# A change to a kernel

A Trainium2 kernel in raw Bass. Each change is traced through the code before it is run; then its result is given, and at the end why.

## The inputs

From the reference program:

~~~python
kernel_name = 'mk_perceiver_d1_seqx_r4_7b1e54'
~~~

The reference program's inputs, by name, type and shape:

~~~text
x: float32 [32, 32, 256]
ctx_1024: float32 [32, 257, 256]
mask_1x1xSxS2_ik1: int32 [1, 1, 32, 257]
L0_xattn_Wq: float32 [256, 256]
L0_xattn_bq: float32 [256]
L0_xattn_Wk: float32 [256, 256]
L0_xattn_bk: float32 [256]
L0_xattn_Wv: float32 [256, 256]
L0_xattn_bv: float32 [256]
L0_xattn_Wo: float32 [256, 256]
L0_xattn_bo: float32 [256]
L0_attn_W_Q: float32 [256, 256]
L0_attn_W_K: float32 [256, 256]
L0_attn_W_V: float32 [256, 256]
L0_attn_W_O: float32 [256, 256]
L0_ffn_router_w: float32 [256, 8]
L0_ffn_w0_kernel: float32 [8, 256, 1368]
L0_ffn_w1_kernel: float32 [8, 256, 1368]
L0_ffn_wo_kernel: float32 [8, 1368, 256]
~~~

## The kernel

This version passes the check below. Parts that the changes do not touch are left out, as marked.

~~~python
from contextlib import ExitStack
import concourse.bass as bass
from concourse import mybir
F32 = mybir.dt.float32
F32R = mybir.dt.float32r
I32 = mybir.dt.int32
ALU = mybir.AluOpType
ACT = mybir.ActivationFunctionType
X = mybir.AxisListType.X
P = 128
B, S, D = 32, 32, 256
SC = 257
NH, DH = 16, 16
KH = D // P
BT = P // S
TT = B // BT
HG = P // S
G = NH // HG
E, CAP = 8, 32
HF = 1368
HT = -(-HF // P)
SL = TT * CAP
WF = 3
SP_ = SL // P
EPS = 1e-5
RW, RH = 4, 3
EQ = 4
NT = EQ * HT
MASKED = -1e20
NC_ = 128 + 128 + 16 + 8 + 8 + 32 + 4 + 8 + 8 + 256
def constants():
# ... lines 32 to 34 left out
    before = (p[:, None] < p[None, :])
# ... lines 36 to 46 left out
    return table
def build(nc, x, ctx_in, mask, weights, xbq, xbk, xbv, xbo, router, w0, w1, wo, table, out):
    with ExitStack() as stack:
        program(nc, stack, x, ctx_in, mask, weights, xbq, xbk, xbv, xbo, router, w0, w1, wo, table, out)
def program(nc, stack, x, ctx_in, mask, weights, xbq, xbk, xbv, xbo, router, w0, w1, wo, table, out):
    def sb(name, shape, dt=F32, scope=stack):
        return scope.enter_context(nc.sbuf_tensor(name, shape, dt))
    def f(ap):
        return ap.bitcast(F32)
    tab = sb("tab", [P, NC_])
    at = [0]
    def column(n):
        at[0] += n
        return tab[:, at[0] - n:at[0]]
    ident, before = column(P), column(P)
# ... lines 62 to 65 left out
    WT_hi = sb("WT_hi", [P, 8, KH, D], F32R)
    WT_lo = sb("WT_lo", [P, 8, KH, D], F32R)
    x_sb = sb("x_sb", [P, TT, D])
# ... lines 69 to 71 left out
    VL_all = sb("VL_all", [P, TT, D], scope=crossed)
# ... lines 73 to 76 left out
    bo_row = sb("bo_row", [P, D])
    router_sb = sb("router_sb", [P, KH, E])
    C_all = sb("C_all", [P, TT, E * CAP])
# ... lines 80 to 82 left out
    mask_i = sb("mask_i", [P, SC], I32, early)
    mask_add = sb("mask_add", [P, SC], scope=early)
    QT = sb("QT", [P, KH, TT * P], scope=early)
    KLT = sb("KLT", [P, KH, B], scope=early)
    ctx_raw = sb("ctx_raw", [P, 4, KH, D], scope=early)
    prep = ExitStack()
    bias_raw = sb("bias_raw", [3 * KH, P], scope=prep)
    xn = sb("xn", [P, TT, D], scope=prep)
    bn = sb("bn", [P, TT, 6], scope=prep)
    mv = sb("mv", [P, TT, 2], scope=prep)
    rstd = sb("rstd", [P, TT], scope=prep)
    xnT_hi = sb("xnT_hi", [P, KH, TT * P], F32R, prep)
    xnT_lo = sb("xnT_lo", [P, KH, TT * P], F32R, prep)
    last_raw = sb("last_raw", [B, D], scope=prep)
    lastT_hi = sb("lastT_hi", [P, KH, B, S], F32R, prep)
    lastT_lo = sb("lastT_lo", [P, KH, B, S], F32R, prep)
    w_raw = sb("w_raw", [P, 8, KH, D], scope=prep)
    prep.close()
    ctxT_hi = sb("ctxT_hi", [P, 2, KH, 2 * P], F32R, early)
    ctxT_lo = sb("ctxT_lo", [P, 2, KH, 2 * P], F32R, early)
    KT = sb("KT", [P, 2, KH, SC + 1], scope=early)
    V = sb("V", [P, 4, 2, D], scope=early)
    Qb = sb("Qb", [P, 2, KH, HG, S], scope=early)
    Sc = sb("Sc", [P, 2, G, SC + 1], scope=early)
    Pr = sb("Pr", [P, 2, G, SC + 1], scope=early)
    nmax = sb("nmax", [P, 2, G], scope=early)
    PT = sb("PT", [P, 2, 2, G, P], scope=early)
    rinv = sb("rinv", [P, NH], scope=early)
    Ot = sb("Ot", [P, D], scope=early)
    OT_hi, OT_lo = sb("OT_hi", [P, KH, P], F32R, early), sb("OT_lo", [P, KH, P], F32R, early)
    ln_bn = {w: sb("ln_bn" + w, [P, 6], scope=early) for w in "bc"}
    ln_mv = {w: sb("ln_mv" + w, [P, 2], scope=early) for w in "bc"}
    ln_r = {w: sb("ln_r" + w, [P, 1], scope=early) for w in "bc"}
    y1, y2 = sb("y1", [P, D], scope=early), sb("y2", [P, D], scope=early)
    yT_hi, yT_lo = sb("yT_hi", [P, KH, P], F32R, early), sb("yT_lo", [P, KH, P], F32R, early)
    qk_s = sb("qk_s", [P, 2 * NH, DH], scope=early)
    qk = sb("qk", [P, 2 * D], scope=early)
    Vs = sb("Vs", [P, 2, NH, DH + 1], scope=early)
    kT = sb("kT", [P, KH, P], scope=early)
    qTb = sb("qTb", [P, KH, BT, HG, S], scope=early)
    sc2 = sb("sc2", [P, 2, 2, BT, S], scope=early)
    pr2 = sb("pr2", [P, 2, 2, BT, S], scope=early)
    mx2, inv2 = (sb(n, [P, NH], scope=early) for n in ("mx2", "inv2"))
    PTd = sb("PTd", [P, G, HG, BT, S], scope=early)
    O2 = sb("O2", [P, D], scope=early)
    O2T_hi, O2T_lo = sb("O2T_hi", [P, KH, P], F32R, early), sb("O2T_lo", [P, KH, P], F32R, early)
# ... lines 129 to 144 left out
    CT = sb("CT", [P, TT, 2, P])
    act = sb("act", [P, RH, SL])
    W2_hi, W2_lo = sb("W2_hi", [P, RW, D], F32R), sb("W2_lo", [P, RW, D], F32R)
    hid = sb("hid", [P, RH, SL])
    hid_hi, hid_lo = sb("hid_hi", [P, RW, SL], F32R), sb("hid_lo", [P, RW, SL], F32R)
    Y = sb("Y", [P, TT, 2, D])
    fin = sb("fin", [P, 4, D])
    bank = stack.enter_context(nc.psum_tensor("bank", [P, 8, 512], F32))
    bk = [bank[:, i, :] for i in range(8)]
    names = """const_in x_in bias_in bo_in last_in w_made w_hi w_lo router_in mask_in xbo_done
        ones_set maskb_set ln1_stats ln1_var ln1_rstd ln1_done
        first_made first_act first_dve
        ctx_turned ctx_hi ctx_lo k_made v_made k_ready kl_ready v_ready qb_ready s_made s_read
        p_ready sums_ready pt_made pt0_ready pt1_ready o_made o_read stats_moved
        a_inv a_last a_add a_norm a_oT_made a_oT_hi a_oT_lo a_wo_made a_x1
        b_bn b_mv b_var b_r b_y b_yT_made b_yT_hi b_yT_lo b_qk_made b_v_made b_cos b_sin b_rope b_v
        b_qkT_made b_kT b_qT b_s0_made b_s_made b_scaled b_max b_shift b_exp b_inv b_pT_made b_pT_act b_pT_dve b_o_made b_o
        b_oT_made b_oT_hi b_oT_lo b_wo_made b_x2
        c_bn c_mv c_var c_r c_y c_yT_made c_yT c_logits_made c_lg c_rounded c_kept r_dve r_shifted r_exp r_chosen r_pos_made r_slots r_first r_both r_disp
        r_x_made r_x_kept diag_zero
        split_act split_dve split_pool h_made gelu_done h_done hhi_done hlo_done y_made
        y_read_act y_read_dve ct_made ct_read comb_made fin_done out_done hi2 turns_ve turns_po""".split()
    sm = {n: stack.enter_context(nc.semaphore(n)) for n in names}
    w_in = [stack.enter_context(nc.semaphore(f"w_in{i}")) for i in range(8)]
    ctx_in_sem = [stack.enter_context(nc.semaphore(f"ctx_in{i}")) for i in range(4)]
    CH = [(0, 4), (4, 8), (8, HT)]
    raw_in = [stack.enter_context(nc.semaphore(f"raw_in{i}")) for i in range(len(CH))]
    def width(t):
        return min(P, HF - t * P)
    def product3(pe, dst, a_hi, a_lo, b_hi, b_lo, first, last):
        pe.matmul(dst, a_hi, b_lo, start=first, stop=False)
        pe.matmul(dst, a_lo, b_hi, start=False, stop=False)
        return pe.matmul(dst, a_hi, b_hi, start=False, stop=last)
    slots = [("bias", 0)] + [("w", i) for i in range(WF)] + [("lastT", 0), ("kl", 0)] + [("vl", c) for c in range(4)]
    slots += [("xT", c) for c in range(4)] + [("q", c) for c in range(4)]
    by_dve = [k in ("w", "xT", "lastT") for k, _ in slots]
    def free_slot(eng, n):
        if n >= 8:
            eng.wait_ge(sm["first_act"], n - 7)
            if any(by_dve[:n - 7]):
                eng.wait_ge(sm["first_dve"], sum(by_dve[:n - 7]))
    NS = len(slots)
    RAW_DMAS = [3, 3, 4]
    def split_ready(eng, e, t):
        for c, (t0, t1) in enumerate(CH):
            if t == t0:
                eng.wait_ge(raw_in[c], 16 * RAW_DMAS[c] * (e + 1))
    def exists(n, count):
        return not isinstance(n, int) or 0 <= n < count
    def beyond(n, least):
        return not isinstance(n, int) or n >= least
    def one(n):
        return slice(n, n + 1) if isinstance(n, int) else bass.ds(n, 1)
    def tile_of(array, t):
        return array[:, one(t), :].rearrange("p a n -> p (a n)")
    def halves(ap):
        return ap.rearrange("p (k n) -> p k n", k=KH)
    def front(t):
        return bk[1] if isinstance(t, int) and t == TT - 1 else bk[2]
    def back(t):
        return bk[5] if isinstance(t, int) and t == TT - 1 else bk[6]
    def values_of(t):
        return Vs[:, int(isinstance(t, int) and t == TT - 1)]
    BATCHES = [(0, TT - 2), (TT - 2, TT)]
    def late_weights(j, u):
        return {0: (3, 4), 1: (5, 6), 2: (7,)}.get(u, ()) if isinstance(j, int) and j == 0 else ()
    def pipeline(step):
        def run(eng):
            for j in range(3):
                step(j)
            with eng.Fori(3, TT - 1) as j:
                step(j)
            step(TT - 1)
        return run
    def wait_freed(eng, name, half_, n, ring):
        eng.wait_ge(sm[name], NT * half_ + max(n - ring + 1, 0) + 1)
    def done(half_, n):
        return NT * half_ + n + 2
    block_ = stack.enter_context(nc.Block())
    @block_.sync
    def _(sp):
        def load_weight(i):
            sp.dma_start(w_raw[:, i, :, :], weights[i].rearrange("(o p) n -> p o n", p=P)).then_inc(w_in[i], 16)
        sp.dma_start(tab[:, :], table).then_inc(sm["const_in"], 16)
        for i in range(WF):
            load_weight(i)
        sp.dma_start(last_raw[:, :], ctx_in[:, SC - 1, :]).then_inc(sm["last_in"], 16)
        for i, vec in enumerate((xbq, xbk, xbv)):
            sp.dma_start(bias_raw[KH * i:KH * i + KH, :], vec.rearrange("(k p) -> k p", p=P)).then_inc(sm["bias_in"], 16)
        sp.dma_start(x_sb[:, :, :], x.rearrange("(j b) s d -> (b s) j d", b=BT)).then_inc(sm["x_in"], 16)
        sp.dma_start(bo_row[:, :], xbo.rearrange("(a n) -> a n", a=1).broadcast_to([P, D])).then_inc(sm["bo_in"], 16)
        for h in range(HG):
            sp.dma_start(mask_i[h * S:(h + 1) * S, :], mask[0, 0]).then_inc(sm["mask_in"], 16)
        def load_ctx(j, first):
            for u in range(4):
                b = 4 * j + u
                if not first:
                    sp.wait_ge(sm["ctx_turned"], b - 3)
                src = ctx_in[bass.ds(b, 1), 0:2 * P, :] if not isinstance(b, int) else ctx_in[b:b + 1, 0:2 * P, :]
                sp.dma_start(ctx_raw[:, u, :, :], src.rearrange("a (t p) d -> p (a t) d", p=P)).then_inc(ctx_in_sem[u], 16)
        load_ctx(0, True)
        for i in range(WF, 8):
            load_weight(i)
        sp.dma_start(router_sb[:, :, :], router.rearrange("(k p) e -> p k e", p=P)).then_inc(sm["router_in"], 16)
        with sp.Fori(1, TT) as j:
            load_ctx(j, False)
        def load_expert(e, first):
            for c, (t0, t1) in enumerate(CH):
                if not first:
                    for s in ("split_act", "split_dve", "split_pool"):
                        sp.wait_ge(sm[s], HT * (e - 1) + t1 + 1)
                a, z = t0 * P, min(t1 * P, HF)
                for n, w in enumerate((w0, w1)):
                    src = w[bass.ds(e, 1), :, a:z] if not first else w[e:e + 1, :, a:z]
                    sp.dma_start(raw01[:, n, :, a:z], src.rearrange("a (k p) n -> p (a k) n", p=P)).then_inc(raw_in[c], 16)
                full = z // P * P
                src = wo[bass.ds(e, 1), a:full, :] if not first else wo[e:e + 1, a:full, :]
                sp.dma_start(raw2[:, t0:full // P, :], src.rearrange("a (t p) n -> p (a t) n", p=P)).then_inc(raw_in[c], 16)
                if full < z:
                    src = wo[bass.ds(e, 1), full:z, :] if not first else wo[e:e + 1, full:z, :]
                    sp.dma_start(raw2[0:z - full, HT - 1, :], src.rearrange("a p n -> p (a n)")).then_inc(raw_in[c], 16)
        sp.wait_ge(sm["o_read"], B)
        sp.wait_ge(sm["stats_moved"], B)
        load_expert(0, True)
        with sp.Fori(1, E) as e:
            load_expert(e, False)
        sp.wait_ge(raw_in[0], 16 * RAW_DMAS[0] * E)
        sp.sem_inc(raw_in[0], 16 * RAW_DMAS[0])
        out_v = out.rearrange("(j b) s d -> (b s) j d", b=BT)
        for j in range(TT):
            sp.wait_ge(sm["fin_done"], j + 1)
            sp.dma_start(out_v[:, j, :], fin[:, j % 4, :]).then_inc(sm["out_done"], 16)
        sp.wait_ge(sm["out_done"], 16 * TT)
    @block_.tensor
    def _(pe):
        pe.wait_ge(sm["const_in"], 16)
        for n, (kind, i) in enumerate(slots):
            dst = bk[n % 8]
            free_slot(pe, n)
            if kind == "bias":
                pe.wait_ge(sm["bias_in"], 48)
                last = pe.transpose(dst[:, 0:3 * KH], bias_raw[:, :], ident[0:3 * KH, 0:3 * KH])
            elif kind == "w":
# ... lines 288 to 298 left out
            elif kind == "q":
                t, n0 = i // 2, i % 2 * 512
                if i == 0:
                    pe.wait_ge(sm["first_act"], n)
                    pe.wait_ge(sm["first_dve"], sum(by_dve[:n]))
                for k in range(KH):
                    last = product3(pe, dst, WT_hi[:, 0, k, t * P:(t + 1) * P], WT_lo[:, 0, k, t * P:(t + 1) * P],
                                    xnT_hi[:, k, n0:n0 + 512], xnT_lo[:, k, n0:n0 + 512], k == 0, k == KH - 1)
            elif kind == "lastT":
                pe.wait_ge(sm["last_in"], 16)
                for k in range(KH):
                    last = pe.transpose(dst[:, k * B:(k + 1) * B], last_raw[:, k * P:(k + 1) * P], ident[0:B, 0:B])
            elif kind == "kl":
                pe.wait_ge(sm["first_act"], n)
                pe.wait_ge(sm["first_dve"], sum(by_dve[:n]))
                for t in range(KH):
                    for k in range(KH):
                        last = product3(pe, dst[:, t * B:(t + 1) * B], WT_hi[:, 1, k, t * P:(t + 1) * P],
                                        WT_lo[:, 1, k, t * P:(t + 1) * P], lastT_hi[:, k, :, 0], lastT_lo[:, k, :, 0],
                                        k == 0, k == KH - 1)
            elif kind == "vl":
                for h in range(2):
                    b = (2 * i + h) * BT
                    for k in range(KH):
                        hi, lo = lastT_hi[:, k, b:b + BT, :], lastT_lo[:, k, b:b + BT, :]
                        last = product3(pe, dst[:, h * D:(h + 1) * D], hi, lo, WT_hi[:, 2, k, :], WT_lo[:, 2, k, :],
                                        k == 0, k == KH - 1)
            last.then_inc(sm["first_made"], 1)
        pe.wait_ge(sm["first_act"], NS)
        pe.wait_ge(sm["first_dve"], sum(by_dve))
        def turn_ctx(b, r, landed):
            if not exists(b, B):
                return
            pe.wait_ge(ctx_in_sem[r], landed)
            if beyond(b, 4):
                pe.wait_ge(sm["pt1_ready"], b - 3)
# ... lines 335 to 411 left out
        def turn_weight(i):
            pe.wait_ge(w_in[i], 16)
            if i >= WF + 2:
                pe.wait_ge(sm["w_lo"], i - WF - 1)
            for k in range(KH):
                for o in range(KH):
                    last = pe.transpose(bk[(2, 6)[(i - WF) % 2]][:, k * D + o * P:k * D + (o + 1) * P],
                                        w_raw[:, i, o, k * P:(k + 1) * P], ident)
            last.then_inc(sm["w_made"], 1)
        def turn_cross(t):
            if not exists(t, TT):
                return
            pe.wait_ge(sm["a_norm"], t + 1)
            if isinstance(t, int) and t == 0:
                pe.wait_ge(sm["w_lo"], 8 - WF)
            if beyond(t, 1) and front(t) is bk[2]:
                pe.wait_ge(sm["b_scaled"], t)
            for k in range(KH):
                last = pe.transpose(front(t)[:, k * P:(k + 1) * P], Ot[:, k * P:(k + 1) * P], ident)
            last.then_inc(sm["a_oT_made"], 1)
        def project_cross(t):
            if not exists(t, TT):
                return
            pe.wait_ge(sm["a_oT_hi"], t + 1)
            pe.wait_ge(sm["a_oT_lo"], t + 1)
            for k in range(KH):
                last = product3(pe, front(t)[:, 0:D], OT_hi[:, k, :], OT_lo[:, k, :], WT_hi[:, 3, k, :], WT_lo[:, 3, k, :],
                                k == 0, k == KH - 1)
            last.then_inc(sm["a_wo_made"], 1)
        def turn_norm(t):
            if not exists(t, TT):
                return
            pe.wait_ge(sm["b_y"], t + 1)
            for k in range(KH):
                last = pe.transpose(front(t)[:, k * P:(k + 1) * P], y1[:, k * P:(k + 1) * P], ident)
            last.then_inc(sm["b_yT_made"], 1)
# ... lines 448 to 461 left out
        def turn_qk(t):
            if not exists(t, TT):
                return
            pe.wait_ge(sm["b_rope"], t + 1)
            pe.wait_ge(sm["b_v"], t + 1)
            for i in range(4):
                last = pe.transpose(front(t)[:, i * P:(i + 1) * P], qk[:, i * P:(i + 1) * P], ident)
            last.then_inc(sm["b_qkT_made"], 1)
# ... lines 470 to 483 left out
        def turn_self_probs(t):
            if not exists(t, TT):
                return
            pe.wait_ge(sm["b_exp"], t + 1)
            for g in range(G):
                last = pe.transpose(back(t)[:, g * P:(g + 1) * P], pr2[:, g % 2, g // 2, :, :], ident)
            last.then_inc(sm["b_pT_made"], 1)
# ... lines 491 to 501 left out
        def turn_self(t):
            if not exists(t, TT):
                return
            pe.wait_ge(sm["b_o"], t + 1)
            for k in range(KH):
                last = pe.transpose(back(t)[:, k * P:(k + 1) * P], O2[:, k * P:(k + 1) * P], ident)
            last.then_inc(sm["b_oT_made"], 1)
        def project_out(t):
            if not exists(t, TT):
                return
            pe.wait_ge(sm["b_oT_hi"], t + 1)
            pe.wait_ge(sm["b_oT_lo"], t + 1)
            for k in range(KH):
                last = product3(pe, back(t)[:, 0:D], O2T_hi[:, k, :], O2T_lo[:, k, :], WT_hi[:, 7, k, :], WT_lo[:, 7, k, :],
                                k == 0, k == KH - 1)
            last.then_inc(sm["b_wo_made"], 1)
        def turn_router(t):
            if not exists(t, TT):
                return
            pe.wait_ge(sm["c_y"], t + 1)
            for k in range(KH):
                last = pe.transpose(back(t)[:, k * P:(k + 1) * P], y2[:, k * P:(k + 1) * P], ident)
            last.then_inc(sm["c_yT_made"], 1)
        def logits(t):
            if not exists(t, TT):
                return
            pe.wait_ge(sm["c_yT"], t + 1)
            for k in range(KH):
                last = pe.matmul(back(t)[:, 0:E], yTf[:, k, :], router_sb[:, k, :], start=k == 0, stop=k == KH - 1)
            last.then_inc(sm["c_logits_made"], 1)
# ... lines 532 to 586 left out
        def positions(k):
            t0, t1 = BATCHES[k]
            n = (t1 - t0) * E
            pe.wait_ge(sm["r_chosen"], k + 1)
            pe.matmul(bk[0][:, 0:2 * n], before, chosen[:, :, t0:t1, :], start=True, stop=True)
            pe.matmul(bk[0][:, 2 * n:3 * n], ones[:, :], chosen[:, 0, t0:t1, :], start=True, stop=True)\
              .then_inc(sm["r_pos_made"], 1)
        def dispatch(t):
            pe.wait_ge(sm["c_kept"], t + 1)
            pe.wait_ge(sm["r_disp"], t + 1)
            if t >= 1:
                pe.wait_ge(sm["r_x_kept"], t)
            for i, src in enumerate((y_hi, y_lo)):
                for m in range(KH):
                    last = pe.matmul(bk[3 + i][:, m * D:(m + 1) * D], src[:, t, m * P:(m + 1) * P], disp[:, t % 2, :],
                                     start=True, stop=True)
            last.then_inc(sm["r_x_made"], 1)
        def turn_weights_of(i):
            if i >= 1:
                pe.wait_ge(sm["ct_read"], i)
            for q in range(4):
                t, k = 2 * i + q // 2, q % 2
                last = pe.transpose(bk[7][:, q * P:(q + 1) * P], C_all[:, t, k * P:(k + 1) * P], ident)
            last.then_inc(sm["ct_made"], 1)
# ... lines 611 to 708 left out
    def _(ac):
        for n, (kind, i) in enumerate(slots):
            src = bk[n % 8]
            ac.wait_ge(sm["first_made"], n + 1)
            if kind == "bias":
                last = ac.activation(bias_col[:, :], src[:, 0:3 * KH], ACT.Copy)
            elif kind == "w":
                last = ac.activation(WT_hi[:, i, :, :], src.rearrange("p (k n) -> p k n", k=KH), ACT.Copy)
            elif kind == "xT":
                last = ac.activation(xnT_hi[:, :, i * D:(i + 1) * D], src.rearrange("p (k n) -> p k n", k=KH), ACT.Copy)
            elif kind == "q":
                t, n0 = i // 2, i % 2 * 512
                last = ac.activation(QT[:, t, n0:n0 + 512], src, ACT.Identity, bias=bq_col[:, t:t + 1])
            elif kind == "lastT":
                last = ac.activation(lastT_hi[:, :, :, :].rearrange("p k b s -> p (k b) s"),
                                     src[:, 0:KH * B].unsqueeze(2).broadcast_to([P, KH * B, S]), ACT.Copy)
            elif kind == "kl":
                for t in range(KH):
                    last = ac.activation(KLT[:, t, :], src[:, t * B:(t + 1) * B], ACT.Identity, bias=bk_col[:, t:t + 1])
            elif kind == "vl":
                last = ac.activation(VL_all[:, 2 * i:2 * i + 2, :], src.rearrange("p (k n) -> p k n", k=2), ACT.Copy)
            last.then_inc(sm["first_act"], 1)
        def split_weight(i):
            ac.wait_ge(sm["w_made"], i - WF + 1)
            ac.activation(WT_hi[:, i, :, :], halves(bk[(2, 6)[(i - WF) % 2]]), ACT.Copy).then_inc(sm["w_hi"], 1)
        def split_ctx(b, r):
            if not exists(b, B):
                return
            ac.wait_ge(sm["ctx_turned"], b + 1)
            if beyond(b, 2):
                ac.wait_ge(sm["v_made"], b - 1)
            ac.activation(ctxT_hi[:, r % 2, :, :], halves(bk[0]), ACT.Copy).then_inc(sm["ctx_hi"], 1)
        def keep_keys(b, r):
            if not exists(b, B):
                return
            ac.wait_ge(sm["k_made"], b + 1)
            if beyond(b, 2):
                ac.wait_ge(sm["s_made"], 2 * b - 2)
            for t in range(KH):
                last = ac.activation(KT[:, r % 2, t, 0:2 * P], bk[1][:, t * D:(t + 1) * D], ACT.Identity,
                                     bias=bk_col[:, t:t + 1])
            last.then_inc(sm["k_ready"], 1)
        def keep_values(b, r):
            if not exists(b, B):
                return
            ac.wait_ge(sm["v_made"], b + 1)
            if beyond(b, 4):
                ac.wait_ge(sm["o_made"], b - 3)
            ac.activation(V[:, r % 4, :, :], bk[7].rearrange("p (t n) -> p t n", t=2), ACT.Copy)\
              .then_inc(sm["v_ready"], 1)
        def exps(b, r, gs):
            if not exists(b, B):
                return
            for g in gs:
                ac.wait_ge(sm["s_read"], 4 * b + g + 1)
                if g == 0 and beyond(b, 2):
                    ac.wait_ge(sm["pt_made"], 2 * b - 2)
                    ac.wait_ge(sm["stats_moved"], b - 1)
                ac.activation(Pr[:, r % 2, g, 0:SC], Sc[:, r % 2, g, 0:SC], ACT.Exp, bias=nmax[:, r % 2, g:g + 1],
                              scale=-1.0, accum_out=Pr[:, r % 2, g, SC:SC + 1]).then_inc(sm["p_ready"], 1)
        def keep_probs(b, r):
            if not exists(b, B):
                return
            ac.wait_ge(sm["pt_made"], 2 * b + 1)
            if beyond(b, 2):
                ac.wait_ge(sm["o_made"], b - 1)
            ac.activation(PT[:, r % 2, 0, :, :], bk[5].rearrange("p (g n) -> p g n", g=G), ACT.Copy)\
              .then_inc(sm["pt0_ready"], 1)
        def keep(t, made, dst, src, ready):
            if not exists(t, TT):
                return
            ac.wait_ge(sm[made], t + 1)
            if made == "b_v_made" and beyond(t, 1) and front(t) is bk[2]:
                ac.wait_ge(sm["b_o_made"], t)
            ac.activation(dst, src, ACT.Copy).then_inc(sm[ready], 1)
        def split_cross(t):
            if not exists(t, TT):
                return
            ac.wait_ge(sm["a_oT_made"], t + 1)
            for k in range(KH):
                last = ac.activation(OT_hi[:, k, :], front(t)[:, k * P:(k + 1) * P], ACT.Identity, bias=bv_col[:, k:k + 1])
            last.then_inc(sm["a_oT_hi"], 1)
        def keep_self_values(t):
            keep(t, "b_v_made", values_of(t)[:, :, 0:DH], front(t)[:, 0:D].rearrange("p (h d) -> p h d", d=DH), "b_v")
        def split_norm(t):
            keep(t, "b_yT_made", yT_hi[:, :, :], halves(front(t)[:, 0:D]), "b_yT_hi")
        def keep_self_keys(t):
            keep(t, "b_qkT_made", kT[:, :, :], halves(front(t)[:, D:2 * D]), "b_kT")
        def split_self(t):
            keep(t, "b_oT_made", O2T_hi[:, :, :], halves(back(t)[:, 0:D]), "b_oT_hi")
        def keep_router(t):
            keep(t, "c_yT_made", yTf[:, :, :], halves(back(t)[:, 0:D]), "c_yT")
        def keep_logits(t):
            if exists(t, TT):
                keep(t, "c_logits_made", tile_of(lg, t), back(t)[:, 0:E], "c_lg")
        def self_exp(t):
            if not exists(t, TT):
                return
            ac.wait_ge(sm["b_shift"], t + 1)
            if beyond(t, 1):
                ac.wait_ge(sm["b_pT_made"], t)
            ac.activation(pr2[:, :, :, :, :], sc2[:, :, :, :, :], ACT.Exp).then_inc(sm["b_exp"], 1)
# ... lines 811 to 855 left out
        def split(half_, n):
            if n >= NT:
                return
            e, t = EQ * half_ + n // HT, n % HT
            w = width(t)
            split_ready(ac, e, t)
            wait_freed(ac, "h_made", half_, n, RW)
            ac.activation(W01_hi[:, n % RW, :, :, 0:w].rearrange("p i k n -> p (i k) n"),
                          raw01[:, :, :, t * P:t * P + w].rearrange("p i k n -> p (i k) n"), ACT.Copy)\
              .then_inc(sm["split_act"], 1)
        def keep_expert(half_, q):
            ac.wait_ge(sm["y_made"], done(half_, HT * q + HT - 1))
            for g in range(2):
                dst = Y[q * CAP:(q + 1) * CAP, g::4, one(half_), :].rearrange("p h a n -> p (h a) n")
                last = ac.activation(dst, halves(bk[6 + q % 2][g * CAP:(g + 1) * CAP, :]), ACT.Copy)
            last.then_inc(sm["y_read_act"], 1)
# ... lines 872 to 875 left out
        def router_exp(k):
            t0, t1 = BATCHES[k]
            ac.wait_ge(sm["r_shifted"], k + 1)
            ac.activation(eq_[:, t0:t1, :], rest[:, t0:t1, :], ACT.Exp).then_inc(sm["r_exp"], 1)
        def keep_inputs(t):
            ac.wait_ge(sm["r_x_made"], t + 1)
            for i, dst in enumerate((XT_hi, XT_lo)):
                last = ac.activation(dst[:, :, :, t * CAP:(t + 1) * CAP],
                                     bk[3 + i].rearrange("p (k e c) -> p k e c", k=KH, e=E), ACT.Copy)
            last.then_inc(sm["r_x_kept"], 1)
        def keep_weights_of(i):
            ac.wait_ge(sm["ct_made"], i + 1)
            ac.activation(CT[:, 2 * i:2 * i + 2, :, :], bk[7].rearrange("p (t k n) -> p t k n", t=2, k=2), ACT.Copy)\
              .then_inc(sm["ct_read"], 1)
# ... lines 890 to 925 left out
        with ac.Fori(0, E // EQ) as half_:
            for n in range(NT):
# ... lines 928 to 933 left out
                wait_freed(ac, "y_made", half_, n, RW)
                ac.activation(hid_hi[0:w, n % RW, :], hid[0:w, n % RH, :], ACT.Copy).then_inc(sm["hhi_done"], 1)
                if n % HT == 2 and n > HT:
                    keep_expert(half_, n // HT - 1)
# ... lines 938 to 942 left out
    def _(ve):
        ve.memset(ones[:, :], 1.0)
        ve.memset(half[:, :], -0.5).then_inc(sm["ones_set"], 1)
        def low(n, kind, i):
            ve.wait_ge(sm["first_act"], n + 1)
            src = bk[n % 8]
            if kind == "w":
                hi, lo = WT_hi[:, i, :, :], WT_lo[:, i, :, :]
            elif kind == "xT":
                hi, lo = xnT_hi[:, :, i * D:(i + 1) * D], xnT_lo[:, :, i * D:(i + 1) * D]
            if kind == "lastT":
                hi, lo = (z[:, :, :, :].rearrange("p k b s -> p (k b) s") for z in (lastT_hi, lastT_lo))
                src = src[:, 0:KH * B].unsqueeze(2).broadcast_to([P, KH * B, S])
            else:
                src = halves(src)
            ve.tensor_tensor(lo, src, f(hi), ALU.subtract).then_inc(sm["first_dve"], 1)
        for n, (kind, i) in enumerate(slots):
            if kind in ("w", "lastT"):
                low(n, kind, i)
        ve.wait_ge(sm["x_in"], 16)
        for j in range(TT):
            ve.bn_stats(bn[:, j, :], x_sb[:, j, :]).then_inc(sm["ln1_stats"], 1)
        ve.wait_ge(sm["ln1_stats"], TT)
        for j in range(TT):
            ve.bn_aggr(mv[:, j, :], bn[:, j, :]).then_inc(sm["ln1_stats"], 1)
        ve.wait_ge(sm["ln1_stats"], 2 * TT)
        ve.tensor_scalar(mv[:, :, 1], mv[:, :, 1], EPS, None, ALU.add).then_inc(sm["ln1_var"], 1)
        ve.wait_ge(sm["ln1_rstd"], 1)
        for j in range(TT):
            ve.tensor_scalar(xn[:, j, :], x_sb[:, j, :], mv[:, j, 0:1], rstd[:, j:j + 1], ALU.subtract, ALU.mult)\
              .then_inc(sm["ln1_done"], 1)
        for n, (kind, i) in enumerate(slots):
            if kind == "xT":
                low(n, kind, i)
        ve.wait_ge(sm["mask_in"], 64)
        ve.tensor_scalar(mask_add[:, :], mask_i[:, :], 0.0, MASKED * 4.0, ALU.is_equal, ALU.mult).then_inc(sm["maskb_set"], 1)
        def split_weight(i):
            ve.wait_ge(sm["w_hi"], i - WF + 1)
            ve.tensor_tensor(WT_lo[:, i, :, :], halves(bk[(2, 6)[(i - WF) % 2]]), f(WT_hi[:, i, :, :]), ALU.subtract)\
              .then_inc(sm["w_lo"], 1)
        def split_ctx(b, r):
            if not exists(b, B):
                return
            ve.wait_ge(sm["ctx_hi"], b + 1)
            if beyond(b, 2):
                ve.wait_ge(sm["v_made"], b - 1)
            ve.tensor_tensor(ctxT_lo[:, r % 2, :, :], halves(bk[0]), f(ctxT_hi[:, r % 2, :, :]), ALU.subtract)\
              .then_inc(sm["ctx_lo"], 1)
# ... lines 991 to 1001 left out
        def rows_of(array, b, r):
            t = b // BT if isinstance(b, int) else (b - r) // BT
            return array[r * S:(r + 1) * S, one(t)]
        def keep_outputs(b, r):
            if not exists(b, B):
                return
            ve.wait_ge(sm["o_made"], b + 1)
            rows = rows_of(O_all, b, r).rearrange("p a n -> p (a n)").rearrange("p (g h d) -> p g h d", g=G, h=HG)
            for h in range(HG):
                src = bk[7][h * S:(h + 1) * S, 0:D].rearrange("p (g h d) -> p g h d", g=G, h=HG)[:, :, h, :]
                last = ve.tensor_copy(rows[:, :, h, :], src)
            last.then_inc(sm["o_read"], 1)
        def move_stats(b, r):
            ve.wait_ge(sm["p_ready"], 4 * b + 4)
            rows = rows_of(stat_all, b, r).rearrange("p a h k -> p (a h) k").rearrange("p (g h) k -> p g h k", h=HG)
            for h in range(HG):
                last = ve.tensor_copy(rows[:, :, h, :], Pr[h * S:(h + 1) * S, r % 2, :, SC - 1:SC + 1])
            last.then_inc(sm["stats_moved"], 1)
        def keep_probs(b, r, part):
            if not exists(b, B):
                return
            if part == 0:
                move_stats(b, r)
                return
            ve.wait_ge(sm["pt_made"], 2 * b + 2)
            if beyond(b, 2):
                ve.wait_ge(sm["o_made"], b - 1)
            ve.tensor_copy(PT[:, r % 2, 1, :, :], bk[0].rearrange("p (g n) -> p g n", g=G)).then_inc(sm["pt1_ready"], 1)
        def invert_sums(t):
            if not exists(t, TT):
                return
            ve.wait_ge(sm["stats_moved"], BT * t + BT)
            if beyond(t, 1):
                ve.wait_ge(sm["a_norm"], t)
            ve.sem_inc(sm["turns_ve"], 1)
            ve.reciprocal(rinv[:, :], stat_all[:, one(t), :, 1].rearrange("p a h -> p (a h)")).then_inc(sm["a_inv"], 1)
        def split_cross(t):
            if not exists(t, TT):
                return
            ve.wait_ge(sm["a_oT_hi"], t + 1)
            for k in range(KH):
                last = ve.scalar_tensor_tensor(out=OT_lo[:, k, :], in0=front(t)[:, k * P:(k + 1) * P], scalar=bv_col[:, k:k + 1],
                                               in1=f(OT_hi[:, k, :]), op0=ALU.add, op1=ALU.subtract)
            last.then_inc(sm["a_oT_lo"], 1)
        def add_and_norm(t, who, part):
# ... lines 1047 to 1057 left out
            added = ("a_x1", "b_x2")[who == "c"]
            ve.tensor_tensor(tile_of(x_sb, t), src[:, 0:D], tile_of(x_sb, t), ALU.add).then_inc(sm[added], 1)
            ve.wait_ge(sm[added], t + 1)
            if beyond(t, 1):
                ve.wait_ge(sm[who + "_y"], t)
            ve.sem_inc(sm["turns_ve"], 1)
            ve.bn_stats(ln_bn[who][:, :], tile_of(x_sb, t)).then_inc(sm[who + "_bn"], 1)
            ve.wait_ge(sm[who + "_bn"], t + 1)
            ve.sem_inc(sm["turns_ve"], 1)
            ve.bn_aggr(ln_mv[who][:, :], ln_bn[who][:, :]).then_inc(sm[who + "_mv"], 1)
            ve.wait_ge(sm[who + "_mv"], t + 1)
            ve.tensor_scalar(ln_mv[who][:, 1:2], ln_mv[who][:, 1:2], EPS, None, ALU.add).then_inc(sm[who + "_var"], 1)
        def low_parts(t, hi_done, lo, src, hi, ready):
            if not exists(t, TT):
                return
            ve.wait_ge(sm[hi_done], t + 1)
            ve.tensor_tensor(lo, src, f(hi), ALU.subtract).then_inc(sm[ready], 1)
        def split_norm(t):
            low_parts(t, "b_yT_hi", yT_lo[:, :, :], halves(front(t)[:, 0:D]), yT_hi[:, :, :], "b_yT_lo")
        def split_self(t):
            low_parts(t, "b_oT_hi", O2T_lo[:, :, :], halves(back(t)[:, 0:D]), O2T_hi[:, :, :], "b_oT_lo")
        def rotate(t):
# ... lines 1080 to 1085 left out
            turned = qk[:, :].rearrange("p (h d) -> p h d", d=DH)
            ve.tensor_tensor(turned, pq, cos16.unsqueeze(1).broadcast_to([P, 2 * NH, DH]), ALU.mult).then_inc(sm["b_cos"], 1)
            ve.tensor_tensor(qk_s[:, :, 0::2], pq[:, :, 1::2], nsin8.unsqueeze(1).broadcast_to([P, 2 * NH, DH // 2]),
                             ALU.mult)
# ... lines 1090 to 1116 left out
        def normalise(t):
            if not exists(t, TT):
                return
            ve.wait_ge(sm["b_o_made"], t + 1)
            sums = back(t)[:, 0:NH * (DH + 1)].rearrange("p (h d) -> p h d", d=DH + 1)
            ve.reciprocal(inv2[:, :], sums[:, :, DH]).then_inc(sm["b_inv"], 1)
            ve.wait_ge(sm["b_inv"], t + 1)
            ve.tensor_tensor(O2[:, :].rearrange("p (h d) -> p h d", d=DH), sums[:, :, 0:DH],
                             inv2[:, :].unsqueeze(2).broadcast_to([P, NH, DH]), ALU.mult).then_inc(sm["b_o"], 1)
        def spread_probs(t):
            if not exists(t, TT):
# ... lines 1128 to 1175 left out
        def chain(ins):
            ins.then_inc(sm["r_dve"], 1)
            count[0] += 1
            ve.wait_ge(sm["r_dve"], count[0])
        def batch(k):
            t = slice(*BATCHES[k])
            n = t.stop - t.start
            return t, n, (lambda a: a[:, t].unsqueeze(2).broadcast_to([P, n, E])), \
                (lambda a: a.unsqueeze(1).broadcast_to([P, n, E]))
        def shift_logits(k):
            t, n, per_expert, _ = batch(k)
            ve.wait_ge(sm["c_lg"], t.stop)
            chain(ve.tensor_reduce(rmax[:, t], lg[:, t, :], X, ALU.max))
            ve.tensor_tensor(rest[:, t, :], lg[:, t, :], per_expert(rmax), ALU.subtract).then_inc(sm["r_shifted"], 1)
        def gates_of(k):
            t, n, per_expert, _ = batch(k)
            ve.wait_ge(sm["r_exp"], k + 1)
            chain(ve.tensor_reduce(rsum[:, t], eq_[:, t, :], X, ALU.add))
            chain(ve.reciprocal(rinv_[:, t], rsum[:, t]))
            chain(ve.tensor_tensor(gates[:, t, :], eq_[:, t, :], per_expert(rinv_), ALU.mult))
# ... lines 1196 to 1221 left out
        def weigh(t):
            ve.tensor_scalar(C_all[:, t, :], slot_no, slot_of[:, 0, t:t + 1], gate[:, 0, t:t + 1], ALU.is_equal, ALU.mult)
            if t >= 2:
                ve.wait_ge(sm["r_both"], t - 1)
            ve.tensor_scalar(second[:, t % 2, :], slot_no, slot_of[:, 1, t:t + 1], gate[:, 1, t:t + 1],
                             ALU.is_equal, ALU.mult).then_inc(sm["r_first"], 1)
        def tokens_of(t):
            ve.wait_ge(sm["r_both"], t + 1)
            if t >= 2:
                ve.wait_ge(sm["r_x_made"], t - 1)
            ve.tensor_scalar(disp[:, t % 2, :], C_all[:, t, :], 0.0, None, ALU.not_equal).then_inc(sm["r_disp"], 1)
        y_, z = TT - 2, TT - 1
        keep_probs(B - 1, (B - 1) % 4, 0)
# ... lines 1235 to 1285 left out
        def split(half_, n):
            if n >= NT:
                return
            e, t = EQ * half_ + n // HT, n % HT
            w = width(t)
            split_ready(ve, e, t)
            ve.wait_ge(sm["split_act"], done(half_, n))
            wait_freed(ve, "h_made", half_, n, RW)
            ve.tensor_tensor(W01_lo[:, n % RW, :, :, 0:w].rearrange("p i k n -> p (i k) n"),
                             raw01[:, :, :, t * P:t * P + w].rearrange("p i k n -> p (i k) n"),
                             f(W01_hi[:, n % RW, :, :, 0:w]).rearrange("p i k n -> p (i k) n"), ALU.subtract)\
              .then_inc(sm["split_dve"], 1)
        def keep_expert(half_, q):
            ve.wait_ge(sm["y_made"], done(half_, HT * q + HT - 1))
            for g in range(2, 4):
                dst = Y[q * CAP:(q + 1) * CAP, g::4, one(half_), :].rearrange("p h a n -> p (h a) n")
                last = ve.tensor_copy(dst, halves(bk[6 + q % 2][g * CAP:(g + 1) * CAP, :]))
            last.then_inc(sm["y_read_dve"], 1)
# ... lines 1304 to 1328 left out
        for j in range(TT):
            ve.wait_ge(sm["comb_made"], j + 1)
            if j >= 4:
                ve.wait_ge(sm["out_done"], 16 * 4)
            ve.tensor_tensor(fin[:, j % 4, :], bk[j][:, 0:D], x_sb[:, j, :], ALU.add).then_inc(sm["fin_done"], 1)
    @block_.gpsimd
    def _(po):
        po.wait_ge(sm["ones_set"], 1)
        po.wait_ge(sm["ln1_var"], 1)
        po.tensor_tensor(rstd[:, :], mv[:, :, 1], half[:, :], ALU.pow).then_inc(sm["ln1_rstd"], 1)
        po.wait_ge(sm["const_in"], 16)
        po.wait_ge(sm["bo_in"], 16)
        po.wait_ge(sm["ln1_done"], TT)
        for j in range(TT):
            po.tensor_tensor(x_sb[:, j, :], x_sb[:, j, :], bo_row[:, :], ALU.add).then_inc(sm["xbo_done"], 1)
        po.wait_ge(sm["first_act"], NS)
        po.wait_ge(sm["first_dve"], sum(by_dve))
        def spread(b, r):
            if not exists(b, B):
                return
            if beyond(b, 2):
                po.wait_ge(sm["s_made"], 2 * b - 2)
            for_b = slice(b * S, (b + 1) * S) if isinstance(b, int) else bass.ds(b * S, S)
            po.tensor_tensor(Qb[:, r % 2, :, :, :], QT[:, :, for_b].unsqueeze(2).broadcast_to([P, KH, HG, S]),
                             block.unsqueeze(1).unsqueeze(3).broadcast_to([P, KH, HG, S]), ALU.mult)\
              .then_inc(sm["qb_ready"], 1)
            po.tensor_copy(KT[:, r % 2, :, 2 * P:SC], KLT[:, :, one(b)]).then_inc(sm["kl_ready"], 1)
        def by_head(ap):
            return ap.rearrange("p (h d) -> p h d", d=DH)
        def finish_cross(t):
            if not exists(t, TT):
                return
            if beyond(t, 1):
                po.wait_ge(sm["a_oT_made"], t)
            po.wait_ge(sm["a_inv"], t + 1)
            prob = stat_all[:, one(t), :, 0].rearrange("p a h -> p (a h)")
            po.tensor_tensor(by_head(Ot[:, :]), by_head(tile_of(VL_all, t)), prob.unsqueeze(2).broadcast_to([P, NH, DH]),
                             ALU.mult).then_inc(sm["a_last"], 1)
            po.wait_ge(sm["o_read"], BT * t + BT)
            po.wait_ge(sm["a_last"], t + 1)
            po.tensor_tensor(Ot[:, :], Ot[:, :], tile_of(O_all, t), ALU.add).then_inc(sm["a_add"], 1)
            po.wait_ge(sm["a_add"], t + 1)
            po.tensor_tensor(by_head(Ot[:, :]), by_head(Ot[:, :]), rinv[:, :].unsqueeze(2).broadcast_to([P, NH, DH]),
                             ALU.mult).then_inc(sm["a_norm"], 1)
        def rotate(t):
            if not exists(t, TT):
                return
            po.wait_ge(sm["b_cos"], t + 1)
            po.wait_ge(sm["b_sin"], t + 1)
            po.tensor_tensor(qk[:, :], qk[:, :], qk_s[:, :, :].rearrange("p h d -> p (h d)"), ALU.add).then_inc(sm["b_rope"], 1)
        def power(t, who):
            if not exists(t, TT):
                return
            po.wait_ge(sm[who + "_var"], t + 1)
            po.tensor_tensor(ln_r[who][:, :], ln_mv[who][:, 1:2], half[:, 0:1], ALU.pow).then_inc(sm[who + "_r"], 1)
        def keep_normed(t):
            if not exists(t, TT):
                return
            po.wait_ge(sm["c_y"], t + 1)
            po.sem_inc(sm["turns_po"], 1)
            po.tensor_copy(tile_of(y_hi, t), y2[:, :]).then_inc(sm["c_rounded"], 1)
            po.wait_ge(sm["c_rounded"], t + 1)
            po.tensor_tensor(tile_of(y_lo, t), y2[:, :], f(tile_of(y_hi, t)), ALU.subtract).then_inc(sm["c_kept"], 1)
        spread(0, 0)
        po.wait_ge(sm["xbo_done"], TT)
        def step(j):
            if isinstance(j, int) and j == 1:
                po.wait_ge(sm["w_lo"], 8 - WF)
                po.memset(PTd[:, :, :, :, :], 0.0)
                po.memset(Vs[:, :, :, DH:DH + 1], 1.0).then_inc(sm["diag_zero"], 1)
# ... lines 1399 to 1410 left out
        def add_choices(t):
            po.wait_ge(sm["r_first"], t + 1)
            po.tensor_tensor(C_all[:, t, :], C_all[:, t, :], second[:, t % 2, :], ALU.add).then_inc(sm["r_both"], 1)
        y_, z = TT - 2, TT - 1
        power(y_ - 1, "c")
# ... lines 1416 to 1444 left out
_SQUARE = ["L0_xattn_Wq", "L0_xattn_Wk", "L0_xattn_Wv", "L0_xattn_Wo", "L0_attn_W_Q", "L0_attn_W_K", "L0_attn_W_V",
           "L0_attn_W_O"]
_INS = ["x", "ctx_1024", "mask_1x1xSxS2_ik1", *_SQUARE, "L0_xattn_bq", "L0_xattn_bk", "L0_xattn_bv", "L0_xattn_bo",
        "L0_ffn_router_w", "L0_ffn_w0_kernel", "L0_ffn_w1_kernel", "L0_ffn_wo_kernel"]
def make(nc, arrays):
    ap = {n: nc.dram_tensor(f"in_{n}", a.shape, mybir.dt.from_np(a.dtype), kind="ExternalInput").ap()
          for n, a in arrays.items()}
    out = nc.dram_tensor("out", (B, S, D), F32, kind="ExternalOutput").ap()
    build(nc, ap["x"], ap["ctx_1024"], ap["mask_1x1xSxS2_ik1"], [ap[n] for n in _SQUARE], ap["L0_xattn_bq"],
          ap["L0_xattn_bk"], ap["L0_xattn_bv"], ap["L0_xattn_bo"], ap["L0_ffn_router_w"], ap["L0_ffn_w0_kernel"],
          ap["L0_ffn_w1_kernel"], ap["L0_ffn_wo_kernel"], ap["table"], out)
def kernel(**inputs):
    import numpy as _np
    import concourse.bacc as _bacc
    from concourse.bass_utils import run_bass_kernel_spmd as _run
    nc = _bacc.Bacc("TRN2", target_bir_lowering=False, num_devices=1)
    arrays = {n: _np.ascontiguousarray(inputs[n]) for n in _INS}
    arrays["table"] = constants()
    make(nc, arrays)
    r = _run(nc, [{f"in_{n}": a for n, a in arrays.items()}], core_ids=[0])
    return r.results[0]["out"]
~~~

## The check

Each version is built for the chip and then run in the instruction-level simulator with its race detector on. The run must end, and the outputs must be finite and agree with the reference within bounds. A version can fail by a data race, a semaphore race, a deadlock, NaN or inf, wrong values, a read of memory that it has not written, or a refusal by the build. The simulator fills memory that was never written with NaN and refuses most reads of bytes that still belong to an earlier tile.

## Change 1, to the kernel above

~~~diff
--- before.py
+++ after.py
@@ -94,8 +94,9 @@
     xnT_hi = sb("xnT_hi", [P, KH, TT * P], F32R, prep)
     xnT_lo = sb("xnT_lo", [P, KH, TT * P], F32R, prep)
     last_raw = sb("last_raw", [B, D], scope=prep)
-    lastT_hi = sb("lastT_hi", [P, KH, B, S], F32R, prep)
-    lastT_lo = sb("lastT_lo", [P, KH, B, S], F32R, prep)
+    lastT_hi = sb("lastT_hi", [P, KH, B], F32R, prep)
+    lastT_lo = sb("lastT_lo", [P, KH, B], F32R, prep)
+    sb("before_w_raw", [P, 2 * KH * B * (S - 1)], scope=prep)
     w_raw = sb("w_raw", [P, 8, KH, D], scope=prep)
     prep.close()
     ctxT_hi = sb("ctxT_hi", [P, 2, KH, 2 * P], F32R, early)
@@ -115,6 +116,7 @@
     ln_r = {w: sb("ln_r" + w, [P, 1], scope=early) for w in "bc"}
     y1, y2 = sb("y1", [P, D], scope=early), sb("y2", [P, D], scope=early)
     yT_hi, yT_lo = sb("yT_hi", [P, KH, P], F32R, early), sb("yT_lo", [P, KH, P], F32R, early)
+    vl = y1[0:B, :]
     qk_s = sb("qk_s", [P, 2 * NH, DH], scope=early)
     qk = sb("qk", [P, 2 * D], scope=early)
     Vs = sb("Vs", [P, 2, NH, DH + 1], scope=early)
@@ -151,7 +153,8 @@
     fin = sb("fin", [P, 4, D])
     bank = stack.enter_context(nc.psum_tensor("bank", [P, 8, 512], F32))
     bk = [bank[:, i, :] for i in range(8)]
-    names = """const_in x_in bias_in bo_in last_in w_made w_hi w_lo router_in mask_in xbo_done
+    vl_rows = nc.dram_tensor("vl_rows", (B, D), F32, kind="Internal").ap()
+    names = """const_in vl_out vl_in bias_in bo_in last_in w_made w_hi w_lo router_in mask_in xbo_done
         ones_set maskb_set ln1_stats ln1_var ln1_rstd ln1_done
         first_made first_act first_dve
         ctx_turned ctx_hi ctx_lo k_made v_made k_ready kl_ready v_ready qb_ready s_made s_read
@@ -165,6 +168,7 @@
         split_act split_dve split_pool h_made gelu_done h_done hhi_done hlo_done y_made
         y_read_act y_read_dve ct_made ct_read comb_made fin_done out_done hi2 turns_ve turns_po""".split()
     sm = {n: stack.enter_context(nc.semaphore(n)) for n in names}
+    x_in = [stack.enter_context(nc.semaphore(f"x_in{i}")) for i in range(TT // 2)]
     w_in = [stack.enter_context(nc.semaphore(f"w_in{i}")) for i in range(8)]
     ctx_in_sem = [stack.enter_context(nc.semaphore(f"ctx_in{i}")) for i in range(4)]
     CH = [(0, 4), (4, 8), (8, HT)]
@@ -175,7 +179,7 @@
         pe.matmul(dst, a_hi, b_lo, start=first, stop=False)
         pe.matmul(dst, a_lo, b_hi, start=False, stop=False)
         return pe.matmul(dst, a_hi, b_hi, start=False, stop=last)
-    slots = [("bias", 0)] + [("w", i) for i in range(WF)] + [("lastT", 0), ("kl", 0)] + [("vl", c) for c in range(4)]
+    slots = [("bias", 0)] + [("w", i) for i in range(WF)] + [("lastT", 0), ("kl", 0), ("vl", 0)]
     slots += [("xT", c) for c in range(4)] + [("q", c) for c in range(4)]
     by_dve = [k in ("w", "xT", "lastT") for k, _ in slots]
     def free_slot(eng, n):
@@ -226,15 +230,14 @@
         def load_weight(i):
             sp.dma_start(w_raw[:, i, :, :], weights[i].rearrange("(o p) n -> p o n", p=P)).then_inc(w_in[i], 16)
         sp.dma_start(tab[:, :], table).then_inc(sm["const_in"], 16)
+        x_v = x.rearrange("(j b) s d -> (b s) j d", b=BT)
+        for i in range(TT // 2):
+            sp.dma_start(x_sb[:, 2 * i:2 * i + 2, :], x_v[:, 2 * i:2 * i + 2, :]).then_inc(x_in[i], 16)
         for i in range(WF):
             load_weight(i)
         sp.dma_start(last_raw[:, :], ctx_in[:, SC - 1, :]).then_inc(sm["last_in"], 16)
         for i, vec in enumerate((xbq, xbk, xbv)):
             sp.dma_start(bias_raw[KH * i:KH * i + KH, :], vec.rearrange("(k p) -> k p", p=P)).then_inc(sm["bias_in"], 16)
-        sp.dma_start(x_sb[:, :, :], x.rearrange("(j b) s d -> (b s) j d", b=BT)).then_inc(sm["x_in"], 16)
-        sp.dma_start(bo_row[:, :], xbo.rearrange("(a n) -> a n", a=1).broadcast_to([P, D])).then_inc(sm["bo_in"], 16)
-        for h in range(HG):
-            sp.dma_start(mask_i[h * S:(h + 1) * S, :], mask[0, 0]).then_inc(sm["mask_in"], 16)
         def load_ctx(j, first):
             for u in range(4):
                 b = 4 * j + u
@@ -243,9 +246,18 @@
                 src = ctx_in[bass.ds(b, 1), 0:2 * P, :] if not isinstance(b, int) else ctx_in[b:b + 1, 0:2 * P, :]
                 sp.dma_start(ctx_raw[:, u, :, :], src.rearrange("a (t p) d -> p (a t) d", p=P)).then_inc(ctx_in_sem[u], 16)
         load_ctx(0, True)
+        sp.dma_start(bo_row[:, :], xbo.rearrange("(a n) -> a n", a=1).broadcast_to([P, D])).then_inc(sm["bo_in"], 16)
+        for h in range(HG):
+            sp.dma_start(mask_i[h * S:(h + 1) * S, :], mask[0, 0]).then_inc(sm["mask_in"], 16)
         for i in range(WF, 8):
             load_weight(i)
         sp.dma_start(router_sb[:, :, :], router.rearrange("(k p) e -> p k e", p=P)).then_inc(sm["router_in"], 16)
+        sp.wait_ge(sm["first_act"], 1 + [k for k, _ in slots].index("vl"))
+        sp.dma_start(vl_rows, vl).then_inc(sm["vl_out"], 16)
+        sp.wait_ge(sm["vl_out"], 16)
+        for j in range(TT):
+            src = vl_rows[BT * j:BT * j + BT, :].unsqueeze(1).broadcast_to([BT, S, D])
+            sp.dma_start(VL_all[:, j, :], src).then_inc(sm["vl_in"], 16)
         with sp.Fori(1, TT) as j:
             load_ctx(j, False)
         def load_expert(e, first):
@@ -314,15 +326,12 @@
                 for t in range(KH):
                     for k in range(KH):
                         last = product3(pe, dst[:, t * B:(t + 1) * B], WT_hi[:, 1, k, t * P:(t + 1) * P],
-                                        WT_lo[:, 1, k, t * P:(t + 1) * P], lastT_hi[:, k, :, 0], lastT_lo[:, k, :, 0],
+                                        WT_lo[:, 1, k, t * P:(t + 1) * P], lastT_hi[:, k, :], lastT_lo[:, k, :],
                                         k == 0, k == KH - 1)
             elif kind == "vl":
-                for h in range(2):
-                    b = (2 * i + h) * BT
-                    for k in range(KH):
-                        hi, lo = lastT_hi[:, k, b:b + BT, :], lastT_lo[:, k, b:b + BT, :]
-                        last = product3(pe, dst[:, h * D:(h + 1) * D], hi, lo, WT_hi[:, 2, k, :], WT_lo[:, 2, k, :],
-                                        k == 0, k == KH - 1)
+                for k in range(KH):
+                    last = product3(pe, dst[0:B, 0:D], lastT_hi[:, k, :], lastT_lo[:, k, :], WT_hi[:, 2, k, :],
+                                    WT_lo[:, 2, k, :], k == 0, k == KH - 1)
             last.then_inc(sm["first_made"], 1)
         pe.wait_ge(sm["first_act"], NS)
         pe.wait_ge(sm["first_dve"], sum(by_dve))
@@ -720,13 +729,12 @@
                 t, n0 = i // 2, i % 2 * 512
                 last = ac.activation(QT[:, t, n0:n0 + 512], src, ACT.Identity, bias=bq_col[:, t:t + 1])
             elif kind == "lastT":
-                last = ac.activation(lastT_hi[:, :, :, :].rearrange("p k b s -> p (k b) s"),
-                                     src[:, 0:KH * B].unsqueeze(2).broadcast_to([P, KH * B, S]), ACT.Copy)
+                last = ac.activation(lastT_hi[:, :, :], src[:, 0:KH * B].rearrange("p (k b) -> p k b", k=KH), ACT.Copy)
             elif kind == "kl":
                 for t in range(KH):
                     last = ac.activation(KLT[:, t, :], src[:, t * B:(t + 1) * B], ACT.Identity, bias=bk_col[:, t:t + 1])
             elif kind == "vl":
-                last = ac.activation(VL_all[:, 2 * i:2 * i + 2, :], src.rearrange("p (k n) -> p k n", k=2), ACT.Copy)
+                last = ac.activation(vl, src[0:B, 0:D], ACT.Copy)
             last.then_inc(sm["first_act"], 1)
         def split_weight(i):
             ac.wait_ge(sm["w_made"], i - WF + 1)
@@ -951,22 +959,23 @@
             elif kind == "xT":
                 hi, lo = xnT_hi[:, :, i * D:(i + 1) * D], xnT_lo[:, :, i * D:(i + 1) * D]
             if kind == "lastT":
-                hi, lo = (z[:, :, :, :].rearrange("p k b s -> p (k b) s") for z in (lastT_hi, lastT_lo))
-                src = src[:, 0:KH * B].unsqueeze(2).broadcast_to([P, KH * B, S])
+                hi, lo = lastT_hi[:, :, :], lastT_lo[:, :, :]
+                src = src[:, 0:KH * B].rearrange("p (k b) -> p k b", k=KH)
             else:
                 src = halves(src)
             ve.tensor_tensor(lo, src, f(hi), ALU.subtract).then_inc(sm["first_dve"], 1)
-        for n, (kind, i) in enumerate(slots):
-            if kind in ("w", "lastT"):
-                low(n, kind, i)
-        ve.wait_ge(sm["x_in"], 16)
         for j in range(TT):
+            if j % 2 == 0:
+                ve.wait_ge(x_in[j // 2], 16)
             ve.bn_stats(bn[:, j, :], x_sb[:, j, :]).then_inc(sm["ln1_stats"], 1)
         ve.wait_ge(sm["ln1_stats"], TT)
         for j in range(TT):
             ve.bn_aggr(mv[:, j, :], bn[:, j, :]).then_inc(sm["ln1_stats"], 1)
         ve.wait_ge(sm["ln1_stats"], 2 * TT)
         ve.tensor_scalar(mv[:, :, 1], mv[:, :, 1], EPS, None, ALU.add).then_inc(sm["ln1_var"], 1)
+        for n, (kind, i) in enumerate(slots):
+            if kind in ("w", "lastT"):
+                low(n, kind, i)
         ve.wait_ge(sm["ln1_rstd"], 1)
         for j in range(TT):
             ve.tensor_scalar(xn[:, j, :], x_sb[:, j, :], mv[:, j, 0:1], rstd[:, j:j + 1], ALU.subtract, ALU.mult)\
@@ -1360,6 +1369,8 @@
                 return
             if beyond(t, 1):
                 po.wait_ge(sm["a_oT_made"], t)
+            if isinstance(t, int) and t == 0:
+                po.wait_ge(sm["vl_in"], 16 * TT)
             po.wait_ge(sm["a_inv"], t + 1)
             prob = stat_all[:, one(t), :, 0].rearrange("p a h -> p (a h)")
             po.tensor_tensor(by_head(Ot[:, :]), by_head(tile_of(VL_all, t)), prob.unsqueeze(2).broadcast_to([P, NH, DH]),
~~~

### Trace

1. Hunks in order.
 - lastT_hi and lastT_lo shrink to [P, KH, B]; a filler `before_w_raw` is placed ahead of w_raw in `prep`.
 - `vl = y1[0:B, :]` is a new name on the `early` buffer y1.
 - `vl_rows`, an Internal DRAM tensor [32, 256]; semaphores vl_out, vl_in and x_in[0..3], with sm["x_in"] gone.
 - slots: one "vl" instead of four.
 - sync queue: x in four pieces first; bo_row and mask after the first context loads; vl to vl_rows, then eight broadcasts into VL_all.
 - tensor engine: kl and vl operands without the S axis; vl output is dst[0:B, 0:D].
 - scalar engine: lastT copy without broadcast; vl copied to `vl`.
 - vector engine: matching lastT operands; LayerNorm statistics ahead of the w and lastT low parts.
 - Pool: finish_cross(0) waits for vl_in >= 128.

2. Constants: BT = 4, TT = 8, HG = 4, G = 4, KH = 2. The filler holds 2*2*32*31 = 3968 floats, 15872 bytes. The old pair took 8192 + 8192 = 16384. The new sum is 256 + 256 + 15872 = 16384, so w_raw keeps its offset and the total does not grow.

3. Slots are now bias 0, w 1-3, lastT 4, kl 5, vl 6, xT 7-10, q 11-14, NS = 15. Slot 8 reuses bank 0 after first_act >= 1. Slot 9 reuses bank 1 after first_act >= 2 and first_dve >= 1. Slot 14 reuses bank 6 (vl) after first_act >= 7 and first_dve >= sum(by_dve[:7]) = 4. The counts follow the list, since every one is computed from `slots` and `by_dve`.

4. Can the vl matmul read lastT or WT early? Slot 5 waits `first_act >= 5` and first_dve >= 4 (w, w, w, lastT). Slot 6 follows on the same engine and needs those same writes. Stationary [128, 32] gives output partitions 0-31, moving is [128, 256], output 256 floats in one bank. Legal, and covered by slot 5's waits.

5. Does the new vector order make a cycle? bn_stats needs x_in[0..3] only, each reached before its two tiles: j = 0, 2, 4, 6. ln1_stats goes to 8, then 16; ln1_var fires with no dependence on PE. The low parts need first_act 2, 3, 4, 5, which need PE transposes and weight DMAs 0-2. PE slot 5 waits for first_dve = 4, which arrives after those. rstd needs ones_set, ln1_var. No cycle. Each x piece has its own semaphore, so no partial count is confused. Pool's later update of x_sb waits for ln1_done = 8, which follows all four x waits.

6. Sync queue: `first_act >= 1 + 6 = 7` is reached with the vl copy. Nothing before slot 6 needs anything the sync queue issues after this wait: tab, weights 0-2, last_raw and the biases are already issued. vl_out reaches 16 before the broadcasts, so DRAM is written before it is read. The eight broadcasts raise vl_in to 128, and Pool waits for 16*8 = 128, the full sum. Contexts 4-31 are issued later and PE waits for them, so no hang follows.

7. The broadcast source is [4, 32, 256] and the destination VL_all[:, j, :] is [128, 256]. Element counts are equal, 32768. Row 4j + q is written to partitions 32q..32q+31, which matches "(b s)". Whether the builder insists on equal ranks cannot be decided from the printed lines; this stays a possible refusal, not a finding.

8. Where does `vl` live? y1 belongs to `early` and is allocated after `prep.close()`, so it takes bytes that prep gave up. Question: are any prep bytes under y1 still in use when vl is written? Offsets are per partition from prep's start.
 Prep: bias_raw 0-512, xn to 8704, bn to 8896, mv to 8960, rstd to 8992, xnT_hi to 17184, xnT_lo to 25376, last_raw to 26400, lastT pair to 26912, filler to 42784, w_raw 42784-59168.
 Each weight takes 2*256*4 = 2048 bytes: weight 3 is at 48928-50976, weight 4 at 50976-53024.
 Early: ctxT_hi to 4096, ctxT_lo to 8192, KT to 12320, V to 20512, Qb to 22560, Sc to 30816, Pr to 39072, nmax to 39104, PT to 47296, rinv to 47360, Ot to 48384, OT_hi to 49408, OT_lo to 50432. The small ln buffers add 72 bytes, or 192 if each is rounded to 32. y1 is then 50504-51528, or 50624-51648.

9. Either way y1 covers the end of w_raw[:, 3] and the start of w_raw[:, 4]. This agrees with a surviving wait: Pool's memsets of PTd and Vs wait for `w_lo >= 8 - WF = 5`, because these early buffers lie on weights 3-7. Ordinary writes of y1 come behind turn_cross(0) in the cross chain.

10. Does anything order the new early write? The writer is `ac.activation(vl, src[0:B, 0:D], ACT.Copy)` after `first_made >= 7`. PE reached slot 6 after w_in[0..2], last_in and the biases. The other writer is `load_weight(i)` for i = 3 and 4, writing all 128 partitions of w_raw. It is issued after load_ctx(0) and before the sync queue's `wait_ge(sm["first_act"], 7)`. That wait stands after the loads, so it does not hold them back. ACT waits for no w_in[3] or w_in[4]. The DMA page of the Trainium skill gives only the full completion semaphore as the sign that data has landed; issue order says nothing here. Partitions 0-31 of these bytes therefore have two unordered writers.

11. The `sp.dma_start(vl_rows, vl)` read is unordered with the same two weight DMAs as well: sync waits only for first_act. If a weight lands last, VL_all gets weight rows. If vl lands last, weights 3 and 4 (xattn Wo and attn W_Q) hold value rows when turn_weight(3) and (4) transpose them; their `w_in[i]` wait does not restore the bytes. Both outcomes are finite but wrong, so even a benign timing damages one side.

12. VL_all is in another scope, `crossed`, allocated before these, and its previous writer was ACT in the same phase. Pool reads it at finish_cross(0) after vl_in = 128, and later tiles follow on that queue. Expert raw loads come after o_read = 32; the definitions of those buffers are left out. Semaphores grow by five, to a total under the 256 on the core, of which some are reserved.

13. Weighing: the slot counts, the statistics move and the DRAM round trip hold. The overlap of y1 with weights 3 and 4 lacks any ordering on every schedule, and it is met before any output comparison. Wrong values would follow behind it. A refusal of the rank-mismatched DMA is a lesser possibility. The forecast is a data race between the scalar copy into `vl` and the weight DMAs.

Verdict before the run: it fails with a data race (chance of passing: 5 in 100).

### Result

The version failed with a data race.

~~~text
RaceCondition: Single-core race (core 0)
WRITE(y1) without proper synchronization with prior op WRITE(w_raw) that updates w_in3 to 16, but this WRITE only waited on w_in3 >= 0. The prior op is SDMA packets on HWDGE queue of SP (qSPDynamicHW) engines 0,1,2,3,4,5,6,7,8,9,10,11,12,13,14,15 (#21 on engine 0).
Prior Instruction I-73 :  SP DMACopy out=[dt.float32@w_raw_set+1536:[[4096, 128], [256, 2], [1, 256]]] in=[dt.float32@in_L0_xattn_Wo_set:[[256, 128], [32768, 2], [1, 256]]] queue=qSPDynamicHW mode=Copy oob_is_err=True cce_op=AluOpType.bypass single_packet=False ant_dge_precooked=True  update:S[w_in3]+=16
Current Instruction I-3604 : ACT Activation wait:S[first_made]>=7 out=[dt.float32@y1_set:[[256, 32], [1, 256]]] in=[dt.float32@bank_set+3072:[[4096, 32], [1, 256]], 0, 1, 0] func=ActivationFunctionType.Copy  update:S[first_act]++1
~~~

## Trying a fix

Step 10 found this fault. I-3604 is the copy into `vl` (`y1`), waiting only for `first_made` >= 7; I-73 is the load of weight 3 that raises `w_in3` to 16. `Ot` instead lies in weight 2, already consumed by slot 3.

~~~diff
--- before.py
+++ after.py
@@ -117,5 +117,5 @@
     y1, y2 = sb("y1", [P, D], scope=early), sb("y2", [P, D], scope=early)
     yT_hi, yT_lo = sb("yT_hi", [P, KH, P], F32R, early), sb("yT_lo", [P, KH, P], F32R, early)
-    vl = y1[0:B, :]
+    vl = Ot[0:B, :]
     qk_s = sb("qk_s", [P, 2 * NH, DH], scope=early)
     qk = sb("qk", [P, 2 * D], scope=early)
~~~

By step 8's offsets `Ot` is 47360-48384, inside weight 2 at 46880-48928. Slot 3 likely waits for `w_in[2]` in left-out lines, and PE order carries that to `first_made` >= 7. Pool first writes `Ot` after `vl_in` >= 128, which follows `vl_out`. No space or semaphore is added. The remaining risk is a fault after I-3604 that the stop hid, such as one in left-out users of `VL_all`'s bytes. Chance of passing: 88 in 100.

The patched version passed the check.

The run confirms that with `vl` on `Ot` the check meets no race, wrong value or refusal; the patched version was not run on a chip. It cures the fault by changing the place, with no wait added, and gives up nothing of the change. That slot 3 waits for `w_in[2]` and reads weight 2 rests on left-out lines, though the paragraph before the patch says "already consumed by slot 3" without that reserve.

## Why change 1 failed

The deciding rule is in the Trainium skill's DMA page: only the full completion count shows that data has landed. Before the change the vl slots were copied straight into `VL_all`, outside `prep` and its reused bytes, and `y1` was first written in the cross chain. Nothing holds the new copy behind the weight load, so a chip can lose value rows or corrupt the weight; no chip run shows it (not run).

The trace in hindsight. The forecast was right, and steps 8 to 10 decided it. Step 11 is false in "If a weight lands last, VL_all gets weight rows" and in "even a benign timing damages one side": a weight that lands after the `vl_rows` read leaves both the rows and the weight right. Damage needs a landing before the copy or between the copy and the end of that read. The runs settle step 7's doubt: the broadcast DMA was built, and the patched version keeps it. Step 11's second hazard, the read of `vl` against the same loads, is gone in the patched version, since `Ot` shares no byte with weights 3 and 4. Step 9's reason is false for PTd: by step 8's count it begins near 70216, past w_raw's end at 59168, while Vs (from 58696 unpadded) does touch weight 7; the verdict does not rest on this. Step 12 leaned on left-out buffer definitions.

To carry over. When a change gives a buffer an earlier first write, and that buffer was allocated over a closed scope, add up the offsets and find what orders that write after every write and every read of the old tenant's bytes, DMAs included; the order may run through another engine's waits.
